# Two transformer layers with attention, cross-attention and routed mixtures of experts

A Trainium2 kernel in raw Bass, and a series of changes to it. Each change is traced through the code, then its result is given.

`front`, `mixture`, `middle` and a second `mixture` share one PSUM tensor, DRAM tables and a few semaphores made in `build`. The attention parts loop over the batch, route each token to its experts and scatter the choices into tables in DRAM. In `mixture` the sync engine streams expert weights into `RING` = 4 slots, GpSimd gathers token rows and adds results back into DRAM, and the tensor engine runs transposes, `up` and `down` matmuls for each tile of 128 rows. The scalar engine copies the row transposes out of PSUM, applies Silu and scales results, and the vector engine forms the gated product. Counting semaphores such as `up`, `silu`, `hidden` and `down`, waited for by tile number, and `ready`, waited for by expert count, order the hand-overs and the reuse of buffers.

## The inputs

The reference program's inputs, by name, type and shape:

~~~text
x: float32 [4, 512, 512]
ctx_2048: float32 [4, 64, 512]
mask_BxS2_bk0: bool [4, 64]
L0_ffn_ln1_w: float32 [512]
L0_ffn_ln2_w: float32 [512]
L0_ffn_kv_d_w: float32 [512, 128]
L0_ffn_q_d_w: float32 [512, 128]
L0_ffn_k_u_w: float32 [128, 256]
L0_ffn_v_u_w: float32 [128, 512]
L0_ffn_q_u_w: float32 [128, 256]
L0_ffn_rope_k_w: float32 [512, 256]
L0_ffn_rope_q_w: float32 [128, 256]
L0_ffn_o_w: float32 [512, 512]
L0_ffn_sh_gate: float32 [512, 256]
L0_ffn_sh_up: float32 [512, 256]
L0_ffn_sh_down: float32 [256, 512]
L0_ffn_r_gate: float32 [7, 512, 256]
L0_ffn_r_up: float32 [7, 512, 256]
L0_ffn_r_down: float32 [7, 256, 512]
L0_ffn_router_w: float32 [512, 7]
L0_ffn_router_b: float32 [7]
L1_ffn_router_w: float32 [32, 512]
L1_ffn_w_gate: float32 [32, 512, 192]
L1_ffn_w_up: float32 [32, 512, 192]
L1_ffn_w_down: float32 [32, 192, 512]
~~~

## The kernel

This version passes the check below. Parts that the changes do not touch are left out, as marked.

~~~python
from contextlib import ExitStack
import concourse.bass as bass
from concourse import mybir
F32, I32, U32, U8 = mybir.dt.float32, mybir.dt.int32, mybir.dt.uint32, mybir.dt.uint8
ALU, ACT, AX = mybir.AluOpType, mybir.ActivationFunctionType, mybir.AxisListType
P = 128
BATCH, SEQ, D = 4, 512, 512
TOKENS = BATCH * SEQ
TILES = TOKENS // P
TPB = SEQ // P
DC = D // P
KEYS = 64
HEADS, HD = 16, 32
ROT = HD // 2
LAT = 128
EPS = 1e-5
SPARE = P
BLOCKS = TOKENS // P
RING = 4
GROUP = 8
RESULTS = 4
AHEAD = 4
CONST = {}
# ... lines 24 to 29 left out
CONST_COLS = _at
class Moe:
    def __init__(self, name, experts, routed, top, inner, scaling):
# ... lines 33 to 41 left out
        self.up = 2 * inner
        self.cols = DC * self.up + len(self.fc) * D
MOE0 = Moe("moe0", 8, 7, 2, 256, 8.0)
MOE1 = Moe("moe1", 32, 32, 8, 192, 1.0)
class Steps:
    def __init__(self, eng, sem, base=0, passed=None):
        self.eng, self.sem, self.base, self.passed, self.n = eng, sem, base, passed, 0
    def did(self, ins):
        ins.then_inc(self.sem, 1)
        self.n += 1
    def wait(self):
        self.eng.wait_ge(self.sem, self.base + self.n)
    def hold(self):
        hold(self.eng, self.sem, self.base + self.n, self.passed)
    def run(self, ins):
        self.did(ins)
        self.wait()
def hold(eng, sem, count, passed):
    eng.wait_ge(sem, count)
    eng.sem_inc(passed, 1)
def since(eng, sem, count):
    if not isinstance(count, int) or count > 0:
        eng.wait_ge(sem, count)
def tile_at(a, i):
    return a[:, bass.ds(i, 1), :].rearrange("p a n -> p (a n)")
def build(nc, a, out, stop=None, debug=None):
    ctx = ExitStack()
    def sb(name, shape, dt=F32):
        return ctx.enter_context(nc.sbuf_tensor(name, shape, dt))
    def sem(name):
        return ctx.enter_context(nc.semaphore(name))
    with ctx:
        m = {
# ... lines 75 to 77 left out
            "psum": ctx.enter_context(nc.psum_tensor("psum", [P, 8, 512], F32)),
# ... lines 79 to 83 left out
        for moe in (MOE0, MOE1):
            n = moe.name
            dram[n] = {
                "rows": nc.dram_tensor(f"{n}_rows", (TOKENS + SPARE, D), F32, kind="Internal").ap(),
                "sum": nc.dram_tensor(f"{n}_sum", (TOKENS + SPARE, D), F32, kind="Internal").ap(),
                "slots": nc.dram_tensor(f"{n}_slots", (moe.blocks * P, 2), F32, kind="Internal").ap(),
            }
        s_init = sem("tables_set")
        m["loaded"] = [sem(f"loaded{u}") for u in range(RING)]
        m["gathered"] = [sem(f"gathered{u}") for u in range(GROUP)]
        m["passed"] = {e: sem(f"passed_{e}") for e in ("dve", "pool", "pe", "sp")}
        front(nc, a, m, c, dram, s_init)
        if stop == "front":
# ... lines 97 to 107 left out
def dump(nc, debug, d, before, moe):
    with nc.semaphore("dumped") as s, nc.Block() as block:
        @block.sync
        def _(sp):
            sp.dma_start(debug[0], d["rows"]).then_inc(s, 16)
            sp.dma_start(debug[1], d["sum"]).then_inc(s, 16)
            sp.dma_start(debug[2], d["slots"]).then_inc(s, 16)
            sp.dma_start(debug[3], before[:, TPB, :]).then_inc(s, 16)
            sp.wait_ge(s, 64)
def route_memory(sb, moe):
    n, k = moe.routed, moe.top
    return {
        "prob": sb(f"{moe.name}_prob", [P, TPB, max(n, 8)]), "logit": sb(f"{moe.name}_logit", [P, TPB, n]),
        "value": sb(f"{moe.name}_value", [P, TPB, 8]), "index": sb(f"{moe.name}_index", [P, TPB, 8], U32),
        "chosen": sb(f"{moe.name}_chosen", [P, TPB, k]), "total": sb(f"{moe.name}_total", [P, TPB, 1]),
        "hot": sb(f"{moe.name}_hot", [P, TPB * k, n]), "picked": sb(f"{moe.name}_picked", [P, TPB * k, n]),
        "mask": sb(f"{moe.name}_mask", [P, TPB, n]), "place": sb(f"{moe.name}_place", [P, TPB, n]),
        "slot_f": sb(f"{moe.name}_slot_f", [P, TPB * k]), "slot": sb(f"{moe.name}_slot", [P, TPB * k], I32),
        "entry": sb(f"{moe.name}_entry", [P, TPB * k, 2]),
    }
def choose(nc, steps, r, moe, c, token, before, masked):
    v, n, k = nc.vector, moe.routed, moe.top
    steps.hold()
    for t in range(TPB):
        steps.did(v.max(r["value"][:, t, :], r["prob"][:, t, :]))
    steps.hold()
    for t in range(TPB):
        steps.did(v.max_index(r["index"][:, t, :], r["value"][:, t, :], r["prob"][:, t, :]))
# ... lines 136 to 154 left out
def places(nc, r, moe, c, m, before, bank):
    n = moe.routed
    for t in range(TPB):
        o = m["psum"][:, bank, t * n:(t + 1) * n]
        nc.tensor.matmul(o, c["earlier"], r["mask"][:, t, :], start=True, stop=False)
        last = nc.tensor.matmul(o, m["ones"][:, :], before[:, t, :], start=False, stop=True)
    return last
# ... lines 162 to 174 left out
def scatter(pool, r, moe, table, written):
    for j in range(TPB * moe.top):
        pool.indirect_dma_start(table, bass.IndirectOffsetOnAxis(r["slot"][:, j:j + 1], 0),
                                r["entry"][:, j, :], None).then_inc(written, 16)
def front(nc, a, m, c, dram, s_init):
    ctx = ExitStack()
    with ctx:
        def sb(name, shape, dt=F32):
            return ctx.enter_context(nc.sbuf_tensor(name, shape, dt))
        def sem(name):
            return ctx.enter_context(nc.semaphore(name))
        ps, x, ctx_sb = m["psum"], m["x"], m["ctx"]
        GH = P // HD
# ... lines 188 to 218 left out
        names = ("const x weights ones_set eps0 rstd0 xn0 xn0_t xn0_ts s0 mean0 shift0 e0 p0 p0_t p0_ts o0 var1 "
                 "rstd1 z zt zts kvd qd kvds qds pp pr pv_ qkp qkr vs qkt qts kts st ntop pexp pt pta ptb pv "
                 "attd hres at ats oproj var2 rms2 hn hnt hnts logit lgs lge masked ranked slotted scattered rows_out "
                 "dve pool ctxt ctxts acts blocks_set").split()
        S = {n: sem("f_" + n) for n in names}
# ... lines 224 to 226 left out
        def _(sp):
            sp.dma_start(m["const"][:, :], a["const"]).then_inc(S["const"], 16)
            for half in range(2):
                sp.dma_start(ctx_sb[half * KEYS:(half + 1) * KEYS, :, :],
                             a["ctx_2048"].rearrange("b k d -> k b d")).then_inc(S["const"], 16)
            sp.dma_start(x[:, :, :], a["x"].rearrange("b (t p) d -> p (b t) d", p=P)).then_inc(S["x"], 16)
            chunks = "(c p) n -> p c n"
            for dst, src in [(w_kvd[:, :, :], a["L0_ffn_kv_d_w"].rearrange(chunks, p=P)),
                             (w_qd[:, :, :], a["L0_ffn_q_d_w"].rearrange(chunks, p=P)),
                             (w_kr[:, :, :], a["L0_ffn_rope_k_w"].rearrange(chunks, p=P)),
                             (w_q[:, 0:D // 2], a["L0_ffn_q_u_w"]), (w_q[:, D // 2:D], a["L0_ffn_rope_q_w"]),
                             (w_ku[:, :], a["L0_ffn_k_u_w"]), (w_vu[:, :], a["L0_ffn_v_u_w"]),
                             (w_o[:, :, :], a["L0_ffn_o_w"].rearrange(chunks, p=P)),
                             (w_rt[:, :, :], a["L0_ffn_router_w"].rearrange(chunks, p=P)),
                             (bias_rt[:, :], a["L0_ffn_router_b"].partition_broadcast(P)),
                             (ln1[:, :], a["L0_ffn_ln1_w"].partition_broadcast(P)),
                             (ln2[:, :], a["L0_ffn_ln2_w"].partition_broadcast(P))]:
                sp.dma_start(dst, src).then_inc(S["weights"], 16)
            for moe in (MOE0, MOE1):
                d = dram[moe.name]
                sp.dma_start(d["slots"].rearrange("(b p) e -> b (p e)", p=P), a[moe.name + "_empty"]).then_inc(s_init, 16)
                for n in ("rows", "sum"):
                    sp.dma_start(d[n][TOKENS:TOKENS + SPARE, :], a["zero_rows"]).then_inc(s_init, 16)
            with sp.Fori(0, BATCH) as b:
                sp.wait_ge(S["hn"], TPB * (b + 1))
                sp.dma_start(r0["sum"][bass.ds(b * SEQ, SEQ), :].rearrange("(t p) d -> p t d", p=P), acc[:, :, :]).then_inc(S["rows_out"], 16)
                sp.dma_start(r0["rows"][bass.ds(b * SEQ, SEQ), :].rearrange("(t p) d -> p t d", p=P), hn[:, :, :]).then_inc(S["rows_out"], 16)
                hold(sp, S["rows_out"], 32 * (b + 1), m["passed"]["sp"])
        @block.gpsimd
        def _(pool):
            g = nc.gpsimd
            g.memset(m["ones"][:, :], 1.0)
            g.memset(m["mean_w"][:, :], 1.0 / KEYS)
            g.memset(m["power"][:, :], -0.5)
            g.memset(m["eps"][:, :], EPS)
            g.memset(m["before0"][:, 0, :], 0.0)
            g.memset(m["before1"][:, 0, :], 0.0)
            g.memset(r["prob"][:, :, :], -1.0).then_inc(S["ones_set"], 1)
            pool.wait_ge(S["ones_set"], 1)
            pool.wait_ge(s_init, 96)
            with pool.Fori(0, BATCH) as b:
                own = Steps(pool, S["pool"], b * 4)
                pool.wait_ge(S["eps0"], b + 1)
                g.tensor_tensor(rstd[:, 0:1], var_e[:, 0:1], m["power"][:, 0:1], ALU.pow).then_inc(S["rstd0"], 1)
                pool.wait_ge(S["var1"], b + 1)
                own.run(g.tensor_tensor(rstd[:, :], var_e[:, :], m["power"][:, 0:TPB], ALU.pow))
                own.run(g.tensor_tensor(rms[:, :], rstd[:, :], rstd[:, :], ALU.mult))
                own.run(g.tensor_tensor(rms[:, :], rms[:, :], mv[:, :, 1], ALU.mult))
                own.run(g.tensor_tensor(rms[:, :], rms[:, :], m["eps"][:, :], ALU.add))
                g.tensor_tensor(rms[:, :], rms[:, :], m["power"][:, 0:TPB], ALU.pow).then_inc(S["rstd1"], 1)
                assert own.n == 4
                pool.wait_ge(S["var2"], b + 1)
                g.tensor_tensor(rms[:, :], var_e[:, :], m["power"][:, 0:TPB], ALU.pow).then_inc(S["rms2"], 1)
                hold(pool, S["slotted"], b + 1, m["passed"]["pool"])
                scatter(pool, r, MOE0, r0["slots"], S["scattered"])
                pool.wait_ge(S["scattered"], 16 * TPB * MOE0.top * (b + 1))
        def prob_t_second(act, sc, b, s, ns):
            act.wait_ge(S["pt"], b * ns + s + 1)
            act.wait_ge(S["pv"], b * ns + s - 1)
            w = (s // (HEADS // 2) + 1) * 2 * P - 512
            sc.activation(prob_t[:, s % 2, 4:4 + w // P, :].rearrange("p c q -> p (c q)"), ps[:, 5, 0:w], ACT.Copy).then_inc(S["ptb"], 1)
        @block.scalar
        def _(act):
            sc = nc.scalar
            with act.Fori(0, BATCH) as b:
                act.wait_ge(S["xn0_t"], b + 1)
                sc.activation(xn_t[:, :, :].rearrange("p c q -> p (c q)"), ps[:, 0, :], ACT.Copy).then_inc(S["xn0_ts"], 1)
                act.wait_ge(S["shift0"], b + 1)
                sc.activation(att0[:, :, :], att0[:, :, :], ACT.Exp).then_inc(S["e0"], 1)
                act.wait_ge(S["p0_t"], b + 1)
                for j in range(2):
                    sc.activation(att0_t[:, 4 * j:4 * j + 4, :].rearrange("p c q -> p (c q)"), ps[:, 4 + j, :], ACT.Copy).then_inc(S["p0_ts"], 1)
                for t in range(TPB):
                    act.wait_ge(S["zt"], b * TPB + t + 1)
                    sc.activation(z_t[:, :, t * P:(t + 1) * P], ps[:, t, :].rearrange("p (c q) -> p c q", q=P), ACT.Copy).then_inc(S["zts"], 1)
                act.wait_ge(S["kvd"], b + 1)
                sc.activation(kv_d[:, :], ps[:, 4, :], ACT.Copy).then_inc(S["kvds"], 1)
                for t in range(TPB):
                    i = t % 2
                    act.wait_ge(S["pp"], b * TPB + t + 1)
                    if t >= 2:
                        act.wait_ge(S["qkt"], b * TPB + t - 1)
                    sc.activation(qk[:, i, :, 0:ROT], ps[:, 2 * i, :].rearrange("p (h e) -> p h e", e=ROT), ACT.Copy).then_inc(S["qkp"], 1)
                    act.wait_ge(S["pv_"], b * TPB + t + 1)
                    sc.activation(v_sb[:, t, :], ps[:, 6 + i, :], ACT.Copy).then_inc(S["vs"], 1)
                    act.wait_ge(S["qkt"], b * TPB + t + 1)
                    sc.activation(q_t[:, :, t * P:(t + 1) * P], ps[:, 4, :].rearrange("p (c q) -> p c q", q=P), ACT.Copy).then_inc(S["qts"], 1)
                NS = TPB * HEADS // 2
                for s in range(NS):
                    i, hp = s // (HEADS // 2), s % (HEADS // 2)
                    n, u = (i + 1) * P, s % 2
                    act.wait_ge(S["ntop"], b * NS + s + 1)
                    if s >= 2:
                        act.wait_ge(S["pt"], b * NS + s - 1)
                    for e in range(2):
                        ins = sc.activation(prob[:, u, e, 0:n], ps[:, 2 * u + e, 0:n], ACT.Exp, bias=neg_top[:, u, e:e + 1],
                                            scale=HD ** -0.5, accum_out=den[:, i, 2 * hp + e:2 * hp + e + 1])
                    ins.then_inc(S["pexp"], 1)
                    if s >= 1 and (s - 1) // (HEADS // 2) >= 2:
                        prob_t_second(act, sc, b, s - 1, NS)
                prob_t_second(act, sc, b, NS - 1, NS)
                for t in range(TPB):
                    act.wait_ge(S["at"], b * TPB + t + 1)
                    if t >= 2:
                        act.wait_ge(S["oproj"], b * TPB + t - 1)
                    sc.activation(att_t[:, t % 2, :, :].rearrange("p c q -> p (c q)"), ps[:, t % 2, :], ACT.Copy).then_inc(S["ats"], 1)
                for t in range(TPB):
                    act.wait_ge(S["hnt"], b * TPB + t + 1)
                    if t >= 2:
                        act.wait_ge(S["logit"], b * TPB + t - 1)
                    sc.activation(hn_t[:, t % 2, :, :].rearrange("p c q -> p (c q)"), ps[:, 4 + t % 2, :], ACT.Copy).then_inc(S["hnts"], 1)
                act.wait_ge(S["lgs"], b + 1)
                sc.activation(r["logit"][:, :, :], r["logit"][:, :, :], ACT.Exp, scale=-1.0).then_inc(S["lge"], 1)
        DVE_STEPS = 115
        @block.vector
        def _(dve):
# ... lines 343 to 363 left out
            with dve.Fori(0, BATCH) as b:
                own = Steps(dve, S["dve"], b * DVE_STEPS, m["passed"]["dve"])
                def stats_of(src, t):
                    own.did(v.bn_stats(stats[:, t, :], src))
                    own.hold()
                    own.did(v.bn_aggr(mv[:, t, :], stats[:, t, :]))
                xq = tile_at(x, b * TPB + TPB - 1)
# ... lines 371 to 390 left out
                own.did(v.tensor_tensor(xq, xq, ps[:, 6, :], ALU.add))
                own.hold()
                for t in range(TPB):
                    stats_of(tile_at(x, b * TPB + t), t)
# ... lines 395 to 419 left out
                NS = TPB * HEADS // 2
# ... lines 421 to 470 left out
        def _(pe):
# ... lines 472 to 481 left out
            with pe.Fori(0, BATCH) as b:
                def four(bank, src):
                    for k in range(DC):
                        last = tr(ps[:, bank, k * P:(k + 1) * P], src[:, k * P:(k + 1) * P], ident)
                    return last
# ... lines 487 to 540 left out
                NS = TPB * HEADS // 2
# ... lines 542 to 577 left out
                for t in range(TPB):
                    pe.wait_ge(S["attd"], b * TPB + t + 1)
                    if t >= 2:
                        pe.wait_ge(S["oproj"], b * TPB + t - 1)
                    four(t % 2, att[:, t, :]).then_inc(S["at"], 1)
                    pe.wait_ge(S["ats"], b * TPB + t + 1)
                    if t >= 2:
# ... lines 585 to 600 left out
def mixture(nc, a, m, c, d, moe, before, out):
    ctx = ExitStack()
    with ctx:
        def sb(name, shape, dt=F32):
            return ctx.enter_context(nc.sbuf_tensor(f"{moe.name}_{name}", shape, dt))
        def sem(name):
            return ctx.enter_context(nc.semaphore(f"{moe.name}_{name}"))
        ps = m["psum"]
        E, N, G, I = moe.experts, moe.tiles, moe.groups, moe.inner
        full, n_fc = E * BLOCKS, len(moe.fc)
        ident = c["ident"]
        w_up = sb("w_up", [P, RING * DC, moe.up])
        w_down = sb("w_down", [P, RING * n_fc, D])
        count_i, tiles_of = sb("count_i", [P, E], I32), sb("tiles_of", [P, E])
        ends, starts = sb("ends", [P, E]), sb("starts", [P, E])
# ... lines 616 to 622 left out
        ids, weight = sb("ids", [P, G * P], I32), sb("weight", [P, G * P])
        idx = [sb(f"idx{u}", [P, 1], I32) for u in range(GROUP)]
        rows = [sb(f"rows{u}", [P, D]) for u in range(GROUP)]
        rows_t = [sb(f"rows_t{u}", [P, DC, P]) for u in range(2)]
        gate, hid = [sb(f"gate{u}", [P, I]) for u in range(2)], [sb(f"hid{u}", [P, I]) for u in range(2)]
        hid_t = [sb(f"hid_t{u}", [P, n_fc, P]) for u in range(2)]
        res = [sb(f"res{u}", [P, D]) for u in range(RESULTS)]
        loaded, gathered = m["loaded"], m["gathered"]
        loaded_0 = 0 if moe is MOE0 else MOE0.loads * (MOE0.experts // RING)
        gathered_0 = 0 if moe is MOE0 else 16 * (MOE0.tiles // GROUP)
        S = {n: sem(n) for n in ("counted chain tiled blocks flipped tables listed ready copied rt rts up silu "
                                 "hidden ht hts down res added stored").split()}
        def groups(eng, body):
            n = N // GROUP
            body(0, False)
            with eng.Fori(1, n - 1) as g:
                body(g, False)
            body(n - 1, True)
        block_ = ctx.enter_context(nc.Block())
        @block_.sync
        def _(sp):
            def load(e, u):
                up = w_up[:, u * DC:(u + 1) * DC, :]
                if isinstance(e, int) and e < moe.first:
                    gate_w, up_w, down_w = a["L0_ffn_sh_gate"], a["L0_ffn_sh_up"], a["L0_ffn_sh_down"]
                else:
                    pick = (lambda w: w[e - moe.first]) if isinstance(e, int) else \
                        (lambda w: w[bass.ds(e - moe.first, 1), :, :].rearrange("a d n -> (a d) n"))
                    names = ("L0_ffn_r_gate", "L0_ffn_r_up", "L0_ffn_r_down") if moe is MOE0 else \
                        ("L1_ffn_w_gate", "L1_ffn_w_up", "L1_ffn_w_down")
                    gate_w, up_w, down_w = (pick(a[n]) for n in names)
                sp.dma_start(up[:, :, 0:I], gate_w.rearrange("(c p) n -> p c n", p=P)).then_inc(loaded[u], 16)
                sp.dma_start(up[:, :, I:2 * I], up_w.rearrange("(c p) n -> p c n", p=P)).then_inc(loaded[u], 16)
                for j, (f, w) in enumerate(moe.fc):
                    sp.dma_start(w_down[0:w, u * n_fc + j, :], down_w[f:f + w, :]).then_inc(loaded[u], 16)
            for u in range(RING):
                load(u, u)
            for u in range(RING):
                sp.wait_ge(loaded[u], loaded_0 + moe.loads)
                sp.sem_inc(S["ready"], 1)
            sp.wait_ge(S["tiled"], 1)
            with sp.Fori(1, E // RING) as g:
                for u in range(RING):
                    free = sp.value_load(starts_i[0:1, bass.ds(g * RING + u - RING + 1, 1)], min_val=1, max_val=N)
                    hold(sp, S["down"], free, m["passed"]["sp"])
                    load(g * RING + u, u)
                    sp.wait_ge(loaded[u], loaded_0 + moe.loads * (g + 1))
                    sp.sem_inc(S["ready"], 1)
            if out is not None:
                sp.wait_ge(S["added"], 16 * N)
                sp.dma_start(out.rearrange("b s d -> (b s) d"), d["sum"][0:TOKENS, :]).then_inc(S["stored"], 16)
                sp.wait_ge(S["stored"], 16)
        @block_.gpsimd
        def _(pool):
            g = nc.gpsimd
            pool.wait_ge(S["blocks"], 1)
            table_rows = d["slots"].rearrange("(b p) e -> b (p e)", p=P)
            for j in range(G):
                pool.indirect_dma_start(table[:, j, :], None, table_rows, bass.IndirectOffsetOnAxis(block[:, j:j + 1], 0)).then_inc(S["tables"], 16)
            pool.wait_ge(S["listed"], 1)
            def gather(t, u):
                since(pool, S["added"], 16 * (t - GROUP + 1))
                g.tensor_copy(idx[u][:, :], ids[:, bass.ds(t, 1)]).then_inc(S["copied"], 1)
                pool.wait_ge(S["copied"], t + 1)
                since(pool, S["rt"], t - GROUP + 1)
                pool.sem_inc(m["passed"]["pool"], 1)
                pool.indirect_dma_start(rows[u][:, :], None, d["rows"], bass.IndirectOffsetOnAxis(idx[u][:, :], 0)).then_inc(gathered[u], 16)
            def tiles(g, last):
                for u in range(GROUP):
                    t = g * GROUP + u
                    if not last or u < GROUP - AHEAD:
                        gather(t + AHEAD, (u + AHEAD) % GROUP)
                    pool.wait_ge(S["res"], t + 1)
                    since(pool, S["added"], 16 * t)
                    pool.sem_inc(m["passed"]["pool"], 1)
                    pool.indirect_dma_start(d["sum"], bass.IndirectOffsetOnAxis(idx[u][:, :], 0), res[u % RESULTS][:, :], None,
                                            compute_op=ALU.add).then_inc(S["added"], 16)
            for t in range(AHEAD):
                gather(t, t)
            groups(pool, tiles)
            pool.wait_ge(S["added"], 16 * N)
        @block_.scalar
        def _(act):
            sc = nc.scalar
            def flip(t, u):
                i = u % 2
                act.wait_ge(S["rt"], t + 1)
                since(act, S["up"], t - 1)
                sc.activation(rows_t[i][:, :, :].rearrange("p c q -> p (c q)"), ps[:, i, :], ACT.Copy).then_inc(S["rts"], 1)
            def silu(t, u):
                i = u % 2
                act.wait_ge(S["up"], t + 1)
                since(act, S["hidden"], t - 1)
                sc.activation(gate[i][:, :], ps[:, 2 + i, 0:I], ACT.Silu).then_inc(S["silu"], 1)
            def tiles(g, last):
                for u in range(GROUP):
                    i, t = u % 2, g * GROUP + u
                    if not last or u < GROUP - 2:
                        flip(t + 2, u)
                    if not last or u < GROUP - 1:
                        silu(t + 1, u + 1)
                    act.wait_ge(S["down"], t + 1)
                    since(act, S["added"], 16 * (t - RESULTS + 1))
                    sc.activation(res[u % RESULTS][:, :], ps[:, 5 + i, :], ACT.Copy, scale=weight[:, bass.ds(t, 1)]).then_inc(S["res"], 1)
            act.wait_ge(S["listed"], 1)
            flip(0, 0)
            flip(1, 1)
            silu(0, 0)
            groups(act, tiles)
        @block_.vector
        def _(dve):
            v = nc.vector
            own = Steps(dve, S["chain"])
            dve.wait_ge(S["counted"], 1)
            if moe.first:
                own.did(v.memset(tiles_of[:, 0:moe.first], float(BLOCKS)))
            own.run(v.tensor_scalar(count_i[:, 0:moe.routed], ps[:, 0, 0:moe.routed], float(P - 1), None, ALU.add))
            own.run(v.tensor_scalar(count_i[:, 0:moe.routed], count_i[:, 0:moe.routed], P.bit_length() - 1, None, ALU.logical_shift_right))
            own.run(v.tensor_scalar(tiles_of[:, moe.first:E], count_i[:, 0:moe.routed], 1.0, None, ALU.max))
            own.run(v.tensor_tensor_scan(ends[:, :], m["ones"][:, 0:E], tiles_of[:, :], 0.0, ALU.mult, ALU.add))
            own.run(v.tensor_tensor(starts[:, :], ends[:, :], tiles_of[:, :], ALU.subtract))
            v.tensor_copy(starts_i[:, :], starts[0:1, :]).then_inc(S["tiled"], 1)
            for j in range(G):
                t = c["tile"][:, j:j + 1]
                own.run(v.tensor_scalar(at_or_before[:, j, :], starts[:, :], t, None, ALU.is_le, ALU.add, accum_out=begun[:, j:j + 1]))
                own.run(v.tensor_tensor(at_or_before[:, j, :], at_or_before[:, j, :], starts[:, :], ALU.mult))
                own.run(v.tensor_reduce(first[:, j:j + 1], at_or_before[:, j, :], AX.X, ALU.max))
                own.did(v.tensor_tensor(valid[:, j:j + 1], t, ends[:, E - 1:E], ALU.is_lt))
                own.run(v.tensor_tensor(first[:, j:j + 1], t, first[:, j:j + 1], ALU.subtract))
                own.run(v.scalar_tensor_tensor(block_f[:, j:j + 1], begun[:, j:j + 1], float(BLOCKS), first[:, j:j + 1], ALU.mult, ALU.add))
                own.run(v.scalar_tensor_tensor(block_f[:, j:j + 1], block_f[:, j:j + 1], -float(BLOCKS + full), valid[:, j:j + 1], ALU.add, ALU.mult))
            own.did(v.tensor_scalar(pair_i[:, :], begun[:, :], -1.0, None, ALU.add))
            v.tensor_scalar(block[:, :], block_f[:, :], float(full), None, ALU.add).then_inc(S["blocks"], 1)
            own.wait()
            own.run(v.tensor_scalar(pair_i[:, :], pair_i[:, :], RING - 1, None, ALU.bitwise_and))
            own.did(v.tensor_copy(pair[:, :, 0], pair_i[:, :]))
            v.tensor_copy(pair[:, :, 1], begun[:, :]).then_inc(S["tiled"], 1)
            dve.wait_ge(S["flipped"], 1)
            for j in range(G):
                own.did(v.tensor_copy(ids[:, j * P:(j + 1) * P], ps[:, 1 + 2 * j, 0:P]))
                own.did(v.tensor_scalar(weight[:, j * P:(j + 1) * P], ps[:, 2 + 2 * j, 0:P], 1.0 / moe.scaling, None, ALU.mult))
            own.wait()
            v.tensor_copy(of_tile[:, :, :].rearrange("p a t -> p (a t)"), ps[0:1, 5, 0:2 * G * P]).then_inc(S["listed"], 1)
            def flip(t, u):
                i = u % 2
                dve.wait_ge(S["ht"], t + 1)
                since(dve, S["down"], t - 1)
                if I % P == 0:
                    last = v.tensor_copy(hid_t[i][:, :, :].rearrange("p c q -> p (c q)"), ps[:, 4, 0:n_fc * P])
                else:
                    for j, (f, w) in enumerate(moe.fc):
                        last = v.tensor_copy(hid_t[i][0:w, j, :], ps[0:w, 4, j * P:(j + 1) * P])
                last.then_inc(S["hts"], 1)
            def tiles(g, last):
                for u in range(GROUP):
                    i, t = u % 2, g * GROUP + u
                    dve.wait_ge(S["silu"], t + 1)
                    since(dve, S["ht"], t - 1)
                    v.tensor_tensor(hid[i][:, :], gate[i][:, :], ps[:, 2 + i, I:2 * I], ALU.mult).then_inc(S["hidden"], 1)
                    flip(t, u)
            groups(dve, tiles)
        @block_.tensor
        def _(pe):
            mm, tr = nc.tensor.matmul, nc.tensor.transpose
            mm(ps[:, 0, 0:moe.routed], m["ones"][:, :], before[:, TPB, :], start=True, stop=True).then_inc(S["counted"], 1)
            pe.wait_ge(S["tiled"], 2)
            pe.wait_ge(S["tables"], 16 * G)
            for j in range(G):
                for e in range(2):
                    tr(ps[:, 1 + 2 * j + e, 0:P], table[:, j, :].rearrange("p (s e) -> p e s", e=2)[:, e, :], ident)
            for e in range(2):
                for j in range(G):
                    last = mm(ps[0:1, 5, (e * G + j) * P:(e * G + j + 1) * P], pair[:, j, e:e + 1], ident, start=True, stop=True)
            last.then_inc(S["flipped"], 1)
            pe.wait_ge(S["listed"], 1)
            def flip(g, u):
                i, t = u % 2, g * GROUP + u
                pe.wait_ge(gathered[u], gathered_0 + 16 * (g + 1))
                since(pe, S["rts"], t - 1)
                for k in range(DC):
                    last = tr(ps[:, i, k * P:(k + 1) * P], rows[u][:, k * P:(k + 1) * P], ident)
                last.then_inc(S["rt"], 1)
            def load(what, t, least, most):
                return pe.value_load(of_tile[0:1, what, bass.ds(t, 1)], min_val=least, max_val=most)
            def up(g, u, at, needed):
                i, t = u % 2, g * GROUP + u
                pe.wait_ge(S["ready"], needed)
                pe.wait_ge(S["rts"], t + 1)
                since(pe, S["hidden"], t - 1)
                for k in range(DC):
                    last = mm(ps[:, 2 + i, 0:2 * I], rows_t[i][:, k, :], w_up[:, bass.ds(at * DC + k, 1), :].rearrange("p a n -> p (a n)"),
                              start=(k == 0), stop=(k == DC - 1))
                last.then_inc(S["up"], 1)
            def tiles(g, last):
                at = load(0, g * GROUP, 0, RING - 1)
                for u in range(GROUP):
                    i, t = u % 2, g * GROUP + u
                    more, over = divmod(u + 1, GROUP)
                    if not last or u < GROUP - 1:
                        at_next, needed = load(0, t + 1, 0, RING - 1), load(1, t + 1, 1, E)
                    pe.wait_ge(S["hidden"], t + 1)
                    since(pe, S["hts"], t)
                    for j, (f, w) in enumerate(moe.fc):
                        done = tr(ps[0:w, 4, j * P:(j + 1) * P], hid[i][:, f:f + w], ident)
                    done.then_inc(S["ht"], 1)
                    if not last or u < GROUP - 2:
                        flip(g + (u + 2) // GROUP, (u + 2) % GROUP)
                    if not last or u < GROUP - 1:
                        up(g + more, over, at_next, needed)
                    pe.wait_ge(S["hts"], t + 1)
                    since(pe, S["res"], t - 1)
                    for j, (f, w) in enumerate(moe.fc):
                        done = mm(ps[:, 5 + i, :], hid_t[i][0:w, j, :], w_down[0:w, bass.ds(at * n_fc + j, 1), :].rearrange("p a n -> p (a n)"),
                                  start=(j == 0), stop=(j == n_fc - 1))
                    done.then_inc(S["down"], 1)
                    at = at_next
            flip(0, 0)
            flip(0, 1)
            up(0, 0, load(0, 0, 0, RING - 1), load(1, 0, 1, E))
            groups(pe, tiles)
def middle(nc, a, m, c, dram):
    ctx = ExitStack()
    with ctx:
        def sb(name, shape, dt=F32):
            return ctx.enter_context(nc.sbuf_tensor("m_" + name, shape, dt))
        def sem(name):
            return ctx.enter_context(nc.semaphore("m_" + name))
        ps, x, ctx_sb = m["psum"], m["x"], m["ctx"]
        N = MOE1.routed
        w_rt = sb("w_rt", [P, DC, N])
        mask_u8, mask, barred = sb("mask_u8", [P, BATCH, KEYS], U8), sb("mask", [P, BATCH, KEYS]), sb("barred", [P, BATCH, KEYS])
        any_key = sb("any_key", [P, BATCH])
        stats, mv, rstd, var_e = sb("stats", [P, TPB, 6]), sb("mv", [P, TPB, 2]), sb("rstd", [P, TPB]), sb("var_e", [P, TPB])
        xn, xn_t = sb("xn", [P, TPB, D]), sb("xn_t", [P, DC, SEQ])
        att, top, den = sb("att", [P, TPB, KEYS]), sb("top", [P, TPB]), sb("den", [P, TPB])
        att_t = sb("att_t", [KEYS, TPB, P])
        x3, hn, hn_t = sb("x3", [P, TPB, D]), sb("hn", [P, TPB, D]), sb("hn_t", [P, 2, DC, P])
        top_l, sum_l = sb("top_l", [P, TPB]), sb("sum_l", [P, TPB])
        r = route_memory(sb, MOE1)
        names = ("w mask x_in var rstd xn xt xts s shift e p pt pts o x3 var2 rstd2 hn hnt hnts logit lsh le masked ranked "
                 "slotted scattered rows_out dve").split()
        S = {n: sem(n) for n in names}
        r0, r1 = dram["moe0"], dram["moe1"]
        block = ctx.enter_context(nc.Block())
        @block.sync
        def _(sp):
            sp.dma_start(mask_u8[:, :, :].rearrange("p b k -> p (b k)"), a["mask_BxS2_bk0"].rearrange("b k -> (b k)").partition_broadcast(P)).then_inc(S["mask"], 16)
            for b in range(BATCH):
                sp.dma_start(x[:, b * TPB:(b + 1) * TPB, :], r0["sum"][b * SEQ:(b + 1) * SEQ, :].rearrange("(t p) d -> p t d", p=P)).then_inc(S["x_in"], 16)
            sp.dma_start(w_rt[:, :, :], a["L1_router_t"].rearrange("(c p) n -> p c n", p=P)).then_inc(S["w"], 16)
            with sp.Fori(0, BATCH) as b:
                sp.wait_ge(S["x3"], TPB * (b + 1))
                sp.dma_start(r1["sum"][bass.ds(b * SEQ, SEQ), :].rearrange("(t p) d -> p t d", p=P), x3[:, :, :]).then_inc(S["rows_out"], 16)
                sp.wait_ge(S["hn"], TPB * (b + 1))
                sp.dma_start(r1["rows"][bass.ds(b * SEQ, SEQ), :].rearrange("(t p) d -> p t d", p=P), hn[:, :, :]).then_inc(S["rows_out"], 16)
                hold(sp, S["rows_out"], 32 * (b + 1), m["passed"]["sp"])
        @block.gpsimd
        def _(pool):
            g = nc.gpsimd
            with pool.Fori(0, BATCH) as b:
                pool.wait_ge(S["var"], b + 1)
                g.tensor_tensor(rstd[:, :], var_e[:, :], m["power"][:, 0:TPB], ALU.pow).then_inc(S["rstd"], 1)
                pool.wait_ge(S["var2"], b + 1)
                g.tensor_tensor(rstd[:, :], var_e[:, :], m["power"][:, 0:TPB], ALU.pow).then_inc(S["rstd2"], 1)
                hold(pool, S["slotted"], b + 1, m["passed"]["pool"])
                scatter(pool, r, MOE1, r1["slots"], S["scattered"])
                pool.wait_ge(S["scattered"], 16 * TPB * MOE1.top * (b + 1))
        @block.scalar
        def _(act):
            sc = nc.scalar
            with act.Fori(0, BATCH) as b:
                for t in range(TPB):
                    act.wait_ge(S["xt"], b * TPB + t + 1)
                    sc.activation(xn_t[:, :, t * P:(t + 1) * P], ps[:, t, :].rearrange("p (c q) -> p c q", q=P), ACT.Copy).then_inc(S["xts"], 1)
                act.wait_ge(S["shift"], b + 1)
                sc.activation(att[:, :, :], att[:, :, :], ACT.Exp).then_inc(S["e"], 1)
                act.wait_ge(S["pt"], b + 1)
                sc.activation(att_t[:, :, :].rearrange("p t q -> p (t q)"), ps[0:KEYS, 5, :], ACT.Copy).then_inc(S["pts"], 1)
                for t in range(TPB):
                    act.wait_ge(S["hnt"], b * TPB + t + 1)
                    if t >= 2:
                        act.wait_ge(S["logit"], b * TPB + t - 1)
                    sc.activation(hn_t[:, t % 2, :, :].rearrange("p c q -> p (c q)"), ps[:, t % 2, :], ACT.Copy).then_inc(S["hnts"], 1)
                act.wait_ge(S["lsh"], b + 1)
                sc.activation(r["logit"][:, :, :], r["logit"][:, :, :], ACT.Exp).then_inc(S["le"], 1)
        DVE_STEPS = 51
        @block.vector
        def _(dve):
# ... lines 911 to 918 left out
            with dve.Fori(0, BATCH) as b:
                own = Steps(dve, S["dve"], b * DVE_STEPS, m["passed"]["dve"])
                def stats_of(src, t):
                    own.did(v.bn_stats(stats[:, t, :], src))
                    own.hold()
                    own.did(v.bn_aggr(mv[:, t, :], stats[:, t, :]))
                for t in range(TPB):
# ... lines 926 to 942 left out
                for t in range(TPB):
                    dve.wait_ge(S["o"], b * TPB + t + 1)
                    v.tensor_tensor(x3[:, t, :], tile_at(x, b * TPB + t), ps[:, 6 + t % 2, :], ALU.add).then_inc(S["x3"], 1)
                    hold(dve, S["x3"], b * TPB + t + 1, m["passed"]["dve"])
                    stats_of(x3[:, t, :], t)
                own.wait()
# ... lines 949 to 968 left out
        def _(pe):
            mm, tr = nc.tensor.matmul, nc.tensor.transpose
            ident = c["ident"]
            pe.wait_ge(S["w"], 16)
            with pe.Fori(0, BATCH) as b:
                def four(bank, src):
                    for k in range(DC):
                        last = tr(ps[:, bank, k * P:(k + 1) * P], src[:, k * P:(k + 1) * P], ident)
                    return last
                for t in range(TPB):
                    pe.wait_ge(S["xn"], b * TPB + t + 1)
                    four(t, xn[:, t, :]).then_inc(S["xt"], 1)
                for t in range(TPB):
                    pe.wait_ge(S["xts"], b * TPB + t + 1)
                    for k in range(DC):
                        last = mm(ps[:, 4, t * KEYS:(t + 1) * KEYS], xn_t[:, k, t * P:(t + 1) * P],
                                  m["ctx_t"][:, bass.ds(b, 1), k, :].rearrange("p a n -> p (a n)"), start=(k == 0), stop=(k == DC - 1))
                last.then_inc(S["s"], 1)
                hold(pe, S["p"], b + 1, m["passed"]["pe"])
                for t in range(TPB):
                    last = tr(ps[0:KEYS, 5, t * P:(t + 1) * P], att[:, t, :], ident)
                last.then_inc(S["pt"], 1)
                hold(pe, S["pts"], b + 1, m["passed"]["pe"])
                for t in range(TPB):
                    if t >= 2:
                        hold(pe, S["x3"], b * TPB + t - 1, m["passed"]["pe"])
                    mm(ps[:, 6 + t % 2, :], att_t[:, t, :], tile_at(ctx_sb, b)[0:KEYS, :], start=True, stop=True).then_inc(S["o"], 1)
                for t in range(TPB):
                    pe.wait_ge(S["hn"], b * TPB + t + 1)
                    if t >= 2:
                        pe.wait_ge(S["hnts"], b * TPB + t - 1)
                    four(t % 2, hn[:, t, :]).then_inc(S["hnt"], 1)
                    pe.wait_ge(S["hnts"], b * TPB + t + 1)
                    for k in range(DC):
                        last = mm(ps[:, 2, t * N:(t + 1) * N], hn_t[:, t % 2, k, :], w_rt[:, k, :], start=(k == 0), stop=(k == DC - 1))
                    last.then_inc(S["logit"], 1)
                pe.wait_ge(S["masked"], 3 + b + 1)
                places(nc, r, MOE1, c, m, m["before1"], 3).then_inc(S["ranked"], 1)
                pe.wait_ge(S["scattered"], 16 * TPB * MOE1.top * (b + 1))
_INS = ["x", "ctx_2048", "mask_BxS2_bk0", "L0_ffn_ln1_w", "L0_ffn_ln2_w", "L0_ffn_kv_d_w", "L0_ffn_q_d_w", "L0_ffn_k_u_w",
# ... lines 1009 to 1011 left out
def constants():
# ... lines 1013 to 1019 left out
    parts = {
# ... lines 1021 to 1023 left out
        "expert": np.tile(np.arange(32), (P, 1)),
        "offset0": np.tile((np.arange(8) + MOE0.first) * TOKENS, (P, 1)),
        "offset1": np.tile(np.arange(32) * TOKENS, (P, 1)),
# ... lines 1027 to 1038 left out
def kernel(**inputs):
# ... lines 1040 to 1046 left out
    aps = {n: nc.dram_tensor(f"in_{n}", v.shape, mybir.dt.from_np(v.dtype), kind="ExternalInput").ap() for n, v in arrays.items()}
    out = nc.dram_tensor("out", (BATCH, SEQ, D), F32, kind="ExternalOutput").ap()
# ... lines 1049 to 1052 left out
~~~

## The check

Each version is built for the chip and then run in the instruction-level simulator with its race detector on. The run must end, and the outputs must be finite and agree with the reference within bounds. A version can fail by a data race (a PSUM bank conflict among them), a semaphore race, a deadlock, NaN or inf, wrong values, a read of memory that it has not written, or a refusal by the build. The simulator fills memory that was never written with NaN and refuses most reads of bytes that still belong to an earlier tile.

## Change 1, to the kernel above

~~~diff
--- before.py
+++ after.py
@@ -717,17 +717,17 @@
             def tiles(g, last):
                 for u in range(GROUP):
                     i, t = u % 2, g * GROUP + u
+                    act.wait_ge(S["up"], t + 1)
+                    since(act, S["hidden"], t - 1)
+                    sc.activation(gate[i][:, :], ps[:, 2 + i, 0:I], ACT.Silu).then_inc(S["silu"], 1)
                     if not last or u < GROUP - 2:
                         flip(t + 2, u)
-                    if not last or u < GROUP - 1:
-                        silu(t + 1, u + 1)
                     act.wait_ge(S["down"], t + 1)
                     since(act, S["added"], 16 * (t - RESULTS + 1))
                     sc.activation(res[u % RESULTS][:, :], ps[:, 5 + i, :], ACT.Copy, scale=weight[:, bass.ds(t, 1)]).then_inc(S["res"], 1)
             act.wait_ge(S["listed"], 1)
             flip(0, 0)
             flip(1, 1)
-            silu(0, 0)
             groups(act, tiles)
         @block_.vector
         def _(dve):
@@ -804,9 +804,9 @@
                 last.then_inc(S["rt"], 1)
             def load(what, t, least, most):
                 return pe.value_load(of_tile[0:1, what, bass.ds(t, 1)], min_val=least, max_val=most)
-            def up(g, u, at, needed):
+            def up(g, u, at):
                 i, t = u % 2, g * GROUP + u
-                pe.wait_ge(S["ready"], needed)
+                pe.wait_ge(S["ready"], load(1, t, 1, E))
                 pe.wait_ge(S["rts"], t + 1)
                 since(pe, S["hidden"], t - 1)
                 for k in range(DC):
@@ -817,9 +817,6 @@
                 at = load(0, g * GROUP, 0, RING - 1)
                 for u in range(GROUP):
                     i, t = u % 2, g * GROUP + u
-                    more, over = divmod(u + 1, GROUP)
-                    if not last or u < GROUP - 1:
-                        at_next, needed = load(0, t + 1, 0, RING - 1), load(1, t + 1, 1, E)
                     pe.wait_ge(S["hidden"], t + 1)
                     since(pe, S["hts"], t)
                     for j, (f, w) in enumerate(moe.fc):
@@ -827,8 +824,10 @@
                     done.then_inc(S["ht"], 1)
                     if not last or u < GROUP - 2:
                         flip(g + (u + 2) // GROUP, (u + 2) % GROUP)
+                    more, over = divmod(u + 1, GROUP)
                     if not last or u < GROUP - 1:
-                        up(g + more, over, at_next, needed)
+                        at_next = load(0, t + 1, 0, RING - 1)
+                        up(g + more, over, at_next)
                     pe.wait_ge(S["hts"], t + 1)
                     since(pe, S["res"], t - 1)
                     for j, (f, w) in enumerate(moe.fc):
@@ -838,7 +837,7 @@
                     at = at_next
             flip(0, 0)
             flip(0, 1)
-            up(0, 0, load(0, 0, 0, RING - 1), load(1, 0, 1, E))
+            up(0, 0, load(0, 0, 0, RING - 1))
             groups(pe, tiles)
 def middle(nc, a, m, c, dram):
     ctx = ExitStack()
~~~

The scalar engine now runs tile t's Silu at the top of iteration t instead of one tile ahead, and the tensor engine reads `of_tile` just before `up`, with the `ready` count loaded inside it. Two things are to be checked: whether the waits among `up`, `silu`, `hidden`, `rt` and `down` form no cycle, and whether `at` and `at_next` hold the right weight slots for each tile's matmuls.

At tile t the Silu waits for `up` at t + 1, which the tensor engine issues in iteration t - 1, or before the loop for tile 0. It raises `silu` to t + 1; the vector engine then raises `hidden`, and the tensor engine raises `ht`. `flip` for tile t + 2 waits for `rts` at t + 1, and `up` for tile t + 1 needs `rts` at t + 2 and `hidden` at t. Those copies precede the Silu of tile t on the scalar engine. The scalar engine's next wait, `rt` at t + 3, needs the tensor engine's `flip` for tile t + 2, which stands behind `hidden` at t + 1, and the Silu for that is already issued. `down` needs `hts` at t + 1 and `res` at t - 1. Every wait points to an earlier step, so no cycle closes. `gate[i]` is rewritten only after `hidden` reaches t - 1, its last reader.

`at_next` is loaded for t + 1 just before `up(g + more, over, at_next)`. At u = 7, `divmod(8, 8)` gives 1 and 0, so `up` works on tile (g + 1) * 8, again t + 1, and loads that tile's `ready` count. The down matmuls use `at`, which `at = at_next` advances only after them. Both hold the right slots.

Verdict: it passes the check.

Result: the version passed the check.

## Change 2, to the kernel above

~~~diff
--- before.py
+++ after.py
@@ -655,18 +655,19 @@
                 sp.dma_start(up[:, :, I:2 * I], up_w.rearrange("(c p) n -> p c n", p=P)).then_inc(loaded[u], 16)
                 for j, (f, w) in enumerate(moe.fc):
                     sp.dma_start(w_down[0:w, u * n_fc + j, :], down_w[f:f + w, :]).then_inc(loaded[u], 16)
+            per = 16 * (2 + n_fc)
             for u in range(RING):
                 load(u, u)
             for u in range(RING):
-                sp.wait_ge(loaded[u], loaded_0 + moe.loads)
+                sp.wait_ge(loaded[u], per)
                 sp.sem_inc(S["ready"], 1)
             sp.wait_ge(S["tiled"], 1)
             with sp.Fori(1, E // RING) as g:
                 for u in range(RING):
                     free = sp.value_load(starts_i[0:1, bass.ds(g * RING + u - RING + 1, 1)], min_val=1, max_val=N)
-                    hold(sp, S["down"], free, m["passed"]["sp"])
+                    sp.wait_ge(S["down"], free)
                     load(g * RING + u, u)
-                    sp.wait_ge(loaded[u], loaded_0 + moe.loads * (g + 1))
+                    sp.wait_ge(loaded[u], per * (g + 1))
                     sp.sem_inc(S["ready"], 1)
             if out is not None:
                 sp.wait_ge(S["added"], 16 * N)
~~~

The weight-load waits in `mixture` now use a local count `per` without `loaded_0`, and the `hold` on `S["down"]` becomes a plain wait. Two things are to be checked: whether each wait on `loaded[u]` covers the current mixture's own loads before `ready` is raised, and whether reloading `w_up` and `w_down` stays ordered after their last readers without the increment of `passed`.

`m["loaded"]` is made once in `build`, so both mixtures count on it. One `load` adds 16 for the gate weights, 16 for the up weights and 16 for each of two `fc` pieces, 64 in all. The first mixture puts 8 experts through 4 slots, so two loads leave each `loaded[u]` at 128. In the second mixture `per` is again 64, and `sp.wait_ge(loaded[u], per)` is met while the new loads have only been issued. `ready` rises to 4. Tile 0 takes slot 0 and needs `ready` at 1, so the first matmul of `up` reads `w_up` with nothing ordering it after the gate DMA. That is a data race.

For the reload, `hold` is a wait followed by `eng.sem_inc(passed, 1)`. The wait on `S["down"]` stays, and the Trainium skill's page on DMA says that waits happen on the issuing sequencer before dispatch, so this order holds. The loop's `per * (g + 1)` lacks the 128 too; that second fault concerns experts from 4 on, and tile 0 meets the first.

Verdict: it fails with a data race.

Result: the version failed with a data race.

~~~text
RaceCondition: Single-core race (core 0)
READ(moe1_w_up) without proper synchronization with prior op WRITE(moe1_w_up) that updates loaded0 to 144, but this READ only waited on loaded0 >= 128. The prior op is SDMA packets on HWDGE queue of SP (qSPDynamicHW) engines 0,1,2,3,4,5,6,7,8,9,10,11,12,13,14,15 (#76 on engine 0).
Prior Instruction I-6290 :  SP DMACopy out=[dt.float32@moe1_w_up_set:[[6144, 128], [384, 4], [1, 192]]] in=[dt.float32@in_L1_ffn_w_gate_set:[[192, 128], [24576, 4], [1, 192]]] queue=qSPDynamicHW mode=Copy oob_is_err=True cce_op=AluOpType.bypass single_packet=False ant_dge_precooked=True  update:S[loaded0]+=16
[cut]
~~~

## Change 3, to the kernel above

~~~diff
--- before.py
+++ after.py
@@ -717,10 +717,11 @@
             def tiles(g, last):
                 for u in range(GROUP):
                     i, t = u % 2, g * GROUP + u
+                    act.wait_ge(S["up"], t + 1)
+                    since(act, S["hidden"], t - 1)
+                    sc.activation(gate[i][:, :], ps[:, 2 + i, 0:I], ACT.Silu).then_inc(S["silu"], 1)
                     if not last or u < GROUP - 2:
                         flip(t + 2, u)
-                    if not last or u < GROUP - 1:
-                        silu(t + 1, u + 1)
                     act.wait_ge(S["down"], t + 1)
                     since(act, S["added"], 16 * (t - RESULTS + 1))
                     sc.activation(res[u % RESULTS][:, :], ps[:, 5 + i, :], ACT.Copy, scale=weight[:, bass.ds(t, 1)]).then_inc(S["res"], 1)
~~~

The scalar engine's loop now issues tile t's Silu at the top of iteration t in place of the call for tile t + 1, and the call `silu(0, 0)` before the loop stays. Two things are to be checked: whether `S["silu"]` reaches t + 1 only once `gate[i]` holds tile t, and whether every write of `gate[i]` is ordered against the vector engine's reads of it.

The prologue still runs `silu(0, 0)`, which waits for `up` at 1, writes `gate[0]` and adds 1 to `S["silu"]`. The loop's first iteration has t = 0: it waits for `up` at 1, writes `gate[0]` and adds 1 again. After the loop's tile t the count is t + 2. The vector engine's wait for `silu` at 2, meant for tile 1, is met by the second write of tile 0, so its read of `gate[1]` has no ordered write before it.

For the writes of `gate[0]`, `since(act, S["hidden"], t - 1)` has the count -1 at t = 0 and emits no wait. `up` at 1 leads back to `rts` at 1, which is the copy of `flip(0, 0)`, issued before the prologue's Silu. Nothing covers that Silu's completion, so two Activations write `gate[0]` unordered, a data race. It is met first because the second Silu stands directly behind the first. These two writes are both tile 0's Silu from bank 2; the shifted count harms a chip too.

Verdict: it fails with a data race.

Result: the version failed with a data race.

~~~text
RaceCondition: Single-core race (core 0)
WRITE(moe0_gate0) without proper synchronization with prior op WRITE(moe0_gate0) which is Activation instruction #443, but this WRITE is only synchronized with Activation instructions through #441.
Prior Instruction I-2893 : ACT Activation wait:S[moe0_up]>=1 out=[dt.float32@moe0_gate0_set:[[256, 128], [1, 256]]] in=[dt.float32@psum_set+1024:[[4096, 128], [1, 256]], 0, 1, 0] func=ActivationFunctionType.Silu  update:S[moe0_silu]++1
Current Instruction I-2895 : ACT Activation wait:S[moe0_up]>=1 out=[dt.float32@moe0_gate0_set:[[256, 128], [1, 256]]] in=[dt.float32@psum_set+1024:[[4096, 128], [1, 256]], 0, 1, 0] func=ActivationFunctionType.Silu  update:S[moe0_silu]++1
~~~
